# A change to a kernel

A Trainium2 kernel in raw Bass. Each change is traced through the code before it is run; then its result is given, and at the end why.

## The inputs

From the reference program:

~~~python
kernel_name = 'mk_lm_tower_d1_tok_ids2048_r4_9b2d18'
~~~

The reference program's inputs, by name, type and shape:

~~~text
x: int32 [64, 128]
L0_tok_base_weight: float32 [32000, 512]
L0_tok_lora_A: float32 [16, 32000]
L0_tok_lora_B: float32 [512, 16]
L0_attn_W_dq: float32 [512, 128]
L0_attn_W_uq: float32 [128, 512]
L0_attn_q_ln_g: float32 [128]
L0_attn_q_ln_b: float32 [128]
L0_attn_W_dkv: float32 [512, 128]
L0_attn_W_ukv: float32 [128, 1024]
L0_attn_kv_ln_g: float32 [128]
L0_attn_kv_ln_b: float32 [128]
L0_attn_W_o: float32 [512, 512]
L0_ffn_sw1: float32 [256, 512]
L0_ffn_swg: float32 [256, 512]
L0_ffn_sw2: float32 [512, 256]
L0_ffn_rw1: float32 [16, 256, 128]
L0_ffn_rwg: float32 [16, 256, 128]
L0_ffn_rw2: float32 [16, 128, 256]
L0_ffn_Wg: float32 [16, 512]
L0_ffn_Wdown: float32 [128, 512]
L0_ffn_Wup: float32 [512, 128]
L0_ffn_biases: float32 [16]
~~~

## The kernel

This version passes the check below. Parts that the changes do not touch are left out, as marked.

~~~python
import concourse.bass as bass
from concourse import mybir
from contextlib import ExitStack
F32 = mybir.dt.float32
F32R = mybir.dt.float32r
BF16 = mybir.dt.bfloat16
I32 = mybir.dt.int32
ALU = mybir.AluOpType
ACT = mybir.ActivationFunctionType
AX = mybir.AxisListType
P = 128
D = 512
DC = D // P
VOCAB, RANK = 32000, 16
HEADS = 16
DH = D // HEADS
HPC = P // DH
SEQS = 64
TILES = 4
TOK = TILES * P
GROUPS = SEQS // TILES
EPS = 1e-5
RSQRT_MAGIC = 0x5F3759DF
NEWTON_OPS = 4 + 3 * 4
MASKED = -1e30
W_DQKV = 0
W_UQ = W_DQKV + DC * 256
W_UK = W_UQ + D
W_UV = W_UK + D
W_O = W_UV + D
W_ATTN = W_O + DC * D
W_PIECES = (slice(0, W_UQ), slice(W_UQ, W_O), slice(W_O, W_ATTN))
def at_least(engine, semaphore, value):
    if not (isinstance(value, int) and value <= 0):
        engine.wait_ge(semaphore, value)
def wait_alone(engine, semaphore, value, passed):
    if not (isinstance(value, int) and value <= 0):
        engine.wait_ge(semaphore, value)
        engine.sem_inc(passed, 1)
def rsqrt_seed(dve, step, base, var, v, nhalf, bits, y):
    dve.tensor_scalar(v, var, EPS, None, ALU.add).then_inc(step, 1)
    dve.tensor_scalar(nhalf, var, EPS, -0.5, ALU.add, ALU.mult).then_inc(step, 1)
    dve.wait_ge(step, base + 1)
    dve.tensor_scalar(bits, v.bitcast(I32), 1, None, ALU.logical_shift_right).then_inc(step, 1)
    dve.wait_ge(step, base + 3)
    dve.tensor_scalar(y.bitcast(I32), bits, -1, RSQRT_MAGIC, ALU.mult, ALU.add).then_inc(step, 1)
def rsqrt_steps(pool, step, base, nhalf, t, y, passed, steps=range(3)):
    for k in steps:
        pool.wait_ge(step, base + 4 + 4 * k)
        pool.tensor_tensor(t, nhalf, y, ALU.mult).then_inc(step, 1)
        pool.wait_ge(step, base + 5 + 4 * k)
        pool.tensor_tensor(t, t, y, ALU.mult).then_inc(step, 1)
        wait_alone(pool, step, base + 6 + 4 * k, passed)
        pool.tensor_scalar(t, t, 1.5, None, ALU.add).then_inc(step, 1)
        pool.wait_ge(step, base + 7 + 4 * k)
        pool.tensor_tensor(y, y, t, ALU.mult).then_inc(step, 1)
def shift_of(pool, done, count, mean, y, t, shift, passed):
    pool.tensor_tensor(t, mean, y, ALU.mult).then_inc(done, 1)
    wait_alone(pool, done, 2 * count + 1, passed)
    pool.tensor_scalar(shift, t, -1.0, None, ALU.mult).then_inc(done, 1)
SLOTS = TILES * DC
INV_LAG, NORM_LAG, T_LAG, PV_LAG = 1, 1, 2, 4
MIDWAY = {1: (("art", 1), ("h", 0), ("h", 1)), 2: (("h", 2), ("v", 0)), 3: (("h", 3), ("q", 2)),
          4: (("v", 2),), 5: (("v", 3),), 7: (("out", 0), ("xt", 3)), 8: (("out", 1),),
          9: (("out", 2),), 14: (("k", 0),)}
END = {0: (("k", 1), ("art", 0)), 1: (("q", 1),), 2: (("v", 1),), 3: (("k", 2),),
       5: (("xt", 0), ("xt", 1)), 6: (("xt", 2),), 7: (("wd", 0), ("wd", 1)),
       9: (("q", 3), ("k", 3)), 10: (("out", 3),), 11: (("ct", 0), ("ct", 1)), 15: (("q", 0),)}
FRONT = ("art", "h", "xt", "wd", "ct")
STATS_AT, NORM_AT, C_NORM_AT = (2, 3), 5, 10
O_HI_AT = {11: 0, 14: 1, 0: 2, 4: 3}
O_LO_AT = {11: 0, 15: 1, 1: 2, 4: 3}
GATHER_AT, RSTD_AT, C_RSTD_AT = 5, 4, 9
INVERT_FIRST = (2, 4, 5, 7, 8, 9, 10, 11, 12, 14, 15)
ON_DVE = (("art", 1), ("q", 0), ("v", 1), ("v", 3))
K_ON_DVE = (2, 3, 1, 2)
SOON, LATER = ("k", "h", "ct", "v", "q", "art", "xt", "wd"), ("out",)
DRAINS = 2
def is_turn(n, which):
    return isinstance(n, int) and n == which
def has_part(n, part, i):
    if part == "out":
        return not (is_turn(n, -1) or is_turn(n, 0))
    if part in FRONT or (part in "qk" and i == 0):
        return not (is_turn(n, GROUPS - 1) or is_turn(n, GROUPS))
    return not (is_turn(n, -1) or is_turn(n, GROUPS))
def uses_of(n):
    return [use for step in range(SLOTS) for use in MIDWAY.get(step, ()) + END.get(step, ())
            if has_part(n, *use)]
def place(n, part, i):
    k = uses_of(n).index((part, i))
    start, first = len(uses_of(-1)), len(uses_of(0))
    each = len(uses_of(1))
    if is_turn(n, -1):
        before = 0
    elif is_turn(n, 0):
        before = start // 2
    elif is_turn(n, GROUPS):
        before = (start + first + each * (GROUPS - 2) + len(uses_of(GROUPS - 1))) // 2
    else:
        before = (each // 2) * n + (start + first - each) // 2
    return k % 2, before + k // 2
def attention_phase(nc, table, tok, lora_b, w_attn, ln, h2):
    with ExitStack() as ctx:
        def sb(name, shape, dt):
            return ctx.enter_context(nc.sbuf_tensor(name, shape, dt))
        def pb(name, shape, dt):
            return ctx.enter_context(nc.psum_tensor(name, shape, dt))
        def sem(name):
            return ctx.enter_context(nc.semaphore(name))
        ident = sb("ident", [P, P], F32)
        ident_r = sb("ident_r", [P, P], F32R)
        ident_b = sb("ident_b", [P, P], BF16)
        mask = sb("mask", [P, HPC, P], BF16)
        gains = sb("gains", [P, 4], F32)
        w_hi = sb("w_hi", [P, W_ATTN], F32R)
        w_lo = sb("w_lo", [P, W_ATTN], F32R)
        lora_raw = sb("lora_raw", [3 * RANK, D], F32)
        lora_hi = sb("lora_hi", [3 * RANK, D], F32R)
        lora_lo = sb("lora_lo", [3 * RANK, D], F32R)
        tok_raw = sb("tok_raw", [P, SEQS], I32)
        tok_neg = sb("tok_neg", [P, SEQS], I32)
        tok_fix = sb("tok_fix", [P, SEQS], I32)
        tok_now = sb("tok_now", [P, TILES], I32)
        gath = sb("gath", [P, TILES, D + RANK], F32)
        ar = sb("ar", [P, TILES, P], F32R)
        arT = sb("arT", [3 * RANK, TOK], F32R)
        h = sb("h", [P, TILES, D], F32)
        res_next = sb("res_next", [P, TILES, D], F32)
        res = sb("res", [P, TILES, D], F32)
        stats = sb("stats", [P, TILES, 6], F32)
        moments = sb("moments", [P, TILES, 2], F32)
        cstats = sb("cstats", [P, 2 * TILES, 6], F32)
        cmoments = sb("cmoments", [P, 2 * TILES, 2], F32)
        nw = sb("nw", [P, 5, 2 * TILES], F32)
        xn = sb("xn", [P, TILES, D], F32)
        xT_hi = sb("xT_hi", [P, DC, TOK], F32R)
        xT_lo = sb("xT_lo", [P, DC, TOK], F32R)
        c = sb("c", [P, TILES, 256], F32)
        cT = sb("cT", [P, 2, TOK], F32)
        cT_hi = sb("cT_hi", [P, 2, TOK], F32R)
        cT_lo = sb("cT_lo", [P, 2, TOK], F32R)
        qT = sb("qT", [P, DC, TOK], F32)
        k_diag = sb("k_diag", [P, DC, TILES, HPC, P], F32)
        raw = k_diag[:, :, :, :, :].rearrange("p a b c d -> p (a b c d)")[:, 0:W_ATTN]
        v = sb("v", [P, TILES, D], F32)
        probs = sb("probs", [P, 4, HPC, P], F32)
        nmax = sb("nmax", [P, 4, HPC], F32)
        total = sb("total", [P, 4, HPC], F32)
        inv = sb("inv", [P, 4, HPC], F32)
        pT = sb("pT", [P, 2, HPC * P], F32)
        oT_hi = sb("oT_hi", [P, DC, TOK], F32R)
        oT_lo = sb("oT_lo", [P, DC, TOK], F32R)
        ps_s = pb("ps_s", [P, 2, HPC, P], F32)
        ps_t = pb("ps_t", [P, 2, HPC * P], F32)
        ps_o = pb("ps_o", [P, 2, TOK], F32)
        work = pb("work", [P, 2, 512], F32)
        loaded = sem("loaded")
        w_loaded = [sem(f"w_loaded{i}") for i in range(len(W_PIECES))]
        lora_loaded = sem("lora_loaded")
        tok_loaded = sem("tok_loaded")
        consts = sem("consts")
        ident_done = sem("ident_done")
        ident_conv = sem("ident_conv")
        w_hi_done = sem("w_hi_done")
        w_lo_done = sem("w_lo_done")
        k_zeroed = sem("k_zeroed")
        lora_split = sem("lora_split")
        lora_placed = sem("lora_placed")
        tok_step = sem("tok_step")
        tok_picked = sem("tok_picked")
        gathered = [sem(f"gathered{t}") for t in range(TILES)]
        ar_zeroed = sem("ar_zeroed")
        ar_split = sem("ar_split")
        work_full = [sem(f"work_full{b}") for b in range(2)]
        work_free = [sem(f"work_free{b}") for b in range(2)]
        h_stats = sem("h_stats")
        h_moments = sem("h_moments")
        newton = sem("newton")
        xn_done = sem("xn_done")
        xT_hi_done = sem("xT_hi_done")
        c_stats = sem("c_stats")
        c_moments = sem("c_moments")
        cT_hi_done = sem("cT_hi_done")
        c_done = sem("c_done")
        cT_done = sem("cT_done")
        scores_full = sem("scores_full")
        max_done = sem("max_done")
        exp_done = sem("exp_done")
        inv_done = sem("inv_done")
        probs_done = sem("probs_done")
        pT_full = sem("pT_full")
        pT_done = sem("pT_done")
        o_full = sem("o_full")
        oT_hi_done = sem("oT_hi_done")
        oT_lo_done = sem("oT_lo_done")
        res_kept = [sem(f"res_kept{t}") for t in range(TILES)]
        res_loaded = [sem(f"res_loaded{t}") for t in range(TILES)]
        stored = [sem(f"stored{t}") for t in range(TILES)]
        dve_passed = sem("dve_passed")
        pool_passed = sem("pool_passed")
        sp_passed = sem("sp_passed")
        block = ctx.enter_context(nc.Block())
        def full(engine, n, part, i):
            bank, before = place(n, part, i)
            engine.wait_ge(work_full[bank], before + 1)
        def empty(engine, n, part, i):
            bank, before = place(n, part, i)
            at_least(engine, work_free[bank], DRAINS * before)
        def drained(engine, n, part, i):
            bank, before = place(n, part, i)
            engine.wait_ge(work_free[bank], DRAINS * (before + 1))
        def bank_of(n, part, i):
            return work[:, place(n, part, i)[0], :]
        def was_read(instruction, n, part, i, drains=DRAINS):
            instruction.then_inc(work_free[place(n, part, i)[0]], drains)
        def slots_of(n):
            return range(0 if is_turn(n, -1) or is_turn(n, GROUPS) else SLOTS)
        def has_slot(n, slot):
            if slot < 0:
                return not (is_turn(n, -1) or is_turn(n, 0))
            return slot in slots_of(n)
        @block.sync
        def _(sp):
# ... lines 225 to 231 left out
            sp.dma_start(lora_hi[RANK:2 * RANK, :].bitcast(F32),
                         lora_lo[RANK:2 * RANK, :].bitcast(F32)).then_inc(lora_placed, 16)
            def turn(n):
                if has_part(n, "out", 0):
                    for t in range(TILES):
                        bank, before = place(n, "out", t)
                        wait_alone(sp, work_free[bank], DRAINS * (before + 1), sp_passed)
                        sp.dma_start(h2[bass.ds((n - 1) * TOK + t * P, P), :],
                                     res[:, t, :]).then_inc(stored[t], 16)
                if slots_of(n):
                    for t in range(TILES):
                        wait_alone(sp, stored[t], 16 * n, sp_passed)
                        wait_alone(sp, res_kept[t], 16 * (n + 1), sp_passed)
                        sp.dma_start(res[:, t, :], res_next[:, t, :]).then_inc(res_loaded[t], 16)
                if has_part(n, "h", 0):
                    for t in range(TILES):
                        bank, before = place(n, "h", t)
                        wait_alone(sp, work_free[bank], DRAINS * (before + 1), sp_passed)
                        wait_alone(sp, res_loaded[t], 16 * (n + 1), sp_passed)
                        sp.dma_start(res_next[:, t, :], h[:, t, :]).then_inc(res_kept[t], 16)
            turn(-1)
            turn(0)
            with sp.Fori(1, GROUPS - 1) as n:
                turn(n)
            turn(GROUPS - 1)
            turn(GROUPS)
            for t in range(TILES):
                sp.wait_ge(stored[t], 16 * GROUPS)
        @block.gpsimd
        def _(pool):
# ... lines 262 to 278 left out
            def wait_gathered(g):
                for t in range(TILES):
                    pool.wait_ge(gathered[t], 16 * (g + 1))
            def newton_of(base, n):
                rsqrt_steps(pool, newton, base, nw[:, 1, 0:n], nw[:, 3, 0:n], nw[:, 4, 0:n],
                            pool_passed)
            def normalise_probs(n, s):
                pool.wait_ge(inv_done, SLOTS * n + s + 1)
                pool.tensor_tensor(probs[:, s % 4, :, :], probs[:, s % 4, :, :],
                                   inv[:, s % 4, :].rearrange("p (h o) -> p h o", o=1).to_broadcast([P, HPC, P]),
                                   ALU.mult).then_inc(probs_done, 1)
            def turn(n):
                ahead = has_part(n, "h", 0)
                for step in range(SLOTS):
                    if has_slot(n, step - NORM_LAG):
                        normalise_probs(n, step - NORM_LAG)
                    if step == GATHER_AT and ahead and not is_turn(n, GROUPS - 2):
                        wait_gathered(n + 1)
                        drained(pool, n, "h", TILES - 1)
                        gather(n + 2)
                        if is_turn(n, -1):
                            pool.wait_ge(w_lo_done, len(W_PIECES))
                            pool.memset(k_diag[:, :, :, :, :], 0.0).then_inc(k_zeroed, 1)
                    if step == RSTD_AT and ahead:
                        newton_of(2 * NEWTON_OPS * (n + 1), TILES)
                    if step == C_RSTD_AT and ahead:
                        newton_of(2 * NEWTON_OPS * (n + 1) + NEWTON_OPS, 2 * TILES)
            gather(0)
            turn(-1)
            turn(0)
            with pool.Fori(1, GROUPS - 2) as n:
                turn(n)
            for n in range(GROUPS - 2, GROUPS + 1):
                turn(n)
        @block.tensor
        def _(pe):
            def split_matmul(out, lhs, rhs, first, last):
                (a_hi, a_lo), (b_hi, b_lo) = lhs, rhs
                pe.matmul(out, a_hi, b_hi, start=first, stop=False)
                pe.matmul(out, a_hi, b_lo, start=False, stop=False)
                return pe.matmul(out, a_lo, b_hi, start=False, stop=last)
            def wts(col, n):
                return w_hi[:, col:col + n], w_lo[:, col:col + n]
            def pair(hi, lo, i, lo_, hi_):
                return hi[:, i, lo_:hi_], lo[:, i, lo_:hi_]
            def ar_turn(n, j):
                if j == 0:
                    pe.wait_ge(ar_split, 3 * (n + 2))
                bank = bank_of(n, "art", j)
                for t in (2 * j, 2 * j + 1):
                    mm = pe.transpose(bank[:, (t % 2) * P:(t % 2 + 1) * P].bitcast(F32R),
                                      ar[:, t, :], ident_r[:, :])
                return mm
            def embed(n, t):
                if t % 2 == 0:
                    drained(pe, n, "art", t // 2)
                return pe.matmul(bank_of(n, "h", t), arT[:, t * P:(t + 1) * P], lora_hi[:, :],
                                 start=True, stop=True)
            def x_turn(n, t):
                pe.wait_ge(xn_done, TILES * (n + 1) + t + 1)
                bank = bank_of(n, "xt", t)
                for m in range(DC):
                    mm = pe.transpose(bank[:, m * P:(m + 1) * P], xn[:, t, m * P:(m + 1) * P],
                                      ident[:, :])
                return mm
            def down(n, j):
                bank = bank_of(n, "wd", j)
                for t in (2 * j, 2 * j + 1):
                    drained(pe, n, "xt", t)
                    for m in range(DC):
                        mm = split_matmul(bank[:, (t % 2) * 256:(t % 2 + 1) * 256],
# ... lines 350 to 352 left out
            def c_turn(n, j):
                pe.wait_ge(c_done, n + 2)
                bank = bank_of(n, "ct", j)
                for t in range(TILES):
                    mm = pe.transpose(bank[:, t * P:(t + 1) * P], c[:, t, j * P:(j + 1) * P],
                                      ident[:, :])
                return mm
            def up(n, part, i):
                if i == 0 and part != "v":
                    drained(pe, n, "ct", int(part == "k"))
                if part == "v":
                    a, b = pair(cT_hi, cT_lo, 1, i * P, (i + 1) * P), wts(W_UV, D)
# ... lines 365 to 368 left out
            def out_proj(n, t):
                pe.wait_ge(oT_lo_done, DC * n)
                for m in range(DC):
                    mm = split_matmul(bank_of(n, "out", t), pair(oT_hi, oT_lo, m, t * P, (t + 1) * P),
                                      wts(W_O + m * D, D), m == 0, m == DC - 1)
                return mm
# ... lines 375 to 384 left out
            def probs_turn(n, s):
                pe.wait_ge(probs_done, SLOTS * n + s + 1)
                at_least(pe, pT_done, SLOTS * n + s - 1)
                for j in range(HPC):
                    mm = pe.transpose(ps_t[:, s % 2, j * P:(j + 1) * P], probs[:, s % 4, j, :], ident[:, :])
                mm.then_inc(pT_full, 1)
# ... lines 391 to 403 left out
            def work_on(n, uses):
                for part, i in uses:
                    if has_part(n, part, i):
                        empty(pe, n, part, i)
                        if part == "art":
                            mm = ar_turn(n, i)
                        elif part == "h":
                            mm = embed(n, i)
                        elif part == "xt":
                            mm = x_turn(n, i)
                        elif part == "wd":
                            mm = down(n, i)
                        elif part == "ct":
                            mm = c_turn(n, i)
                        elif part == "out":
# ... lines 419 to 421 left out
                        mm.then_inc(work_full[place(n, part, i)[0]], 1)
            def turn(n):
                for step in range(SLOTS):
                    if step > 0 and has_slot(n, step):
                        scores(n, step)
                    work_on(n, MIDWAY.get(step, ()))
                    if has_slot(n, step - T_LAG):
                        probs_turn(n, step - T_LAG)
                    if has_slot(n, step - PV_LAG):
                        heads_out(n, step - PV_LAG)
                    if step == 0 and has_slot(n, 0):
                        scores(n, 0)
                    work_on(n, END.get(step, ()))
            pe.wait_ge(ident_conv, 2)
            pe.wait_ge(lora_placed, 16)
            pe.wait_ge(w_lo_done, len(W_PIECES))
            turn(-1)
            turn(0)
            with pe.Fori(1, GROUPS - 1) as n:
                turn(n)
            turn(GROUPS - 1)
            turn(GROUPS)
        @block.scalar
        def _(act):
            def ar_copy(n, j):
                was_read(act.activation(arT[:, 2 * j * P:(2 * j + 2) * P],
                                        bank_of(n, "art", j)[0:3 * RANK, 0:2 * P], ACT.Copy), n, "art", j)
            def x_hi(n, t):
                act.activation(xT_hi[:, :, t * P:(t + 1) * P],
                               bank_of(n, "xt", t).rearrange("p (m k) -> p m k", m=DC),
                               ACT.Copy).then_inc(xT_hi_done, 1)
            def c_hi(n, j):
                if j == 0:
                    full(act, n, "ct", j)
                else:
                    act.wait_ge(cT_done, 2 * (n + 1) + 1)
                act.activation(cT_hi[:, j, :], bank_of(n, "ct", j), ACT.Identity,
                               scale=gains[:, 2 * j:2 * j + 1],
                               bias=gains[:, 2 * j + 1:2 * j + 2]).then_inc(cT_hi_done, 1)
            def c_copy(n, j):
                was_read(act.activation(c[:, 2 * j:2 * j + 2, :].rearrange("p t k -> p (t k)"),
                                        bank_of(n, "wd", j), ACT.Copy), n, "wd", j)
            def q_copy(n, i):
                was_read(act.activation(qT[:, i, :], bank_of(n, "q", i), ACT.Copy, scale=DH ** -0.5),
                         n, "q", i)
            def k_copy(n, i):
                if is_turn(n, -1):
                    act.wait_ge(k_zeroed, 1)
                for j in range(K_ON_DVE[i], HPC):
# ... lines 471 to 474 left out
            def v_copy(n, t):
                was_read(act.activation(v[:, t, :], bank_of(n, "v", t), ACT.Copy), n, "v", t)
# ... lines 477 to 483 left out
            def pT_copy(n, s):
                act.wait_ge(pT_full, SLOTS * n + s + 1)
                at_least(act, o_full, SLOTS * n + s - 1)
                act.activation(pT[:, s % 2, :], ps_t[:, s % 2, :], ACT.Copy).then_inc(pT_done, 1)
            def o_hi(n, m):
                if m == 0 and has_part(n, "out", TILES - 1):
                    full(act, n, "out", TILES - 1)
                act.wait_ge(o_full, SLOTS * (n - (m >= 2)) + TILES * (m + 1))
                act.activation(oT_hi[:, m, :], ps_o[:, m % 2, :], ACT.Copy).then_inc(oT_hi_done, 1)
            def read_work(n, uses):
                for part, i in uses:
                    if part == "ct" and has_part(n, part, i):
                        c_hi(n, i)
                    elif (has_part(n, part, i) and part in ("art", "xt", "wd", "q", "k", "v")
                          and (part, i) not in ON_DVE):
                        full(act, n, part, i)
                        if part == "art":
                            ar_copy(n, i)
                        elif part == "xt":
                            x_hi(n, i)
                        elif part == "wd":
                            c_copy(n, i)
                        elif part == "q":
                            q_copy(n, i)
                        elif part == "k":
                            k_copy(n, i)
                        else:
                            v_copy(n, i)
            def turn(n):
                if not is_turn(n, -1):
                    read_work(n - 1, END[SLOTS - 1])
                for step in range(SLOTS):
                    if step > 0:
                        read_work(n, END.get(step - 1, ()))
                    if step in O_HI_AT and has_slot(n, 0 if O_HI_AT[step] < 2 else -1):
                        o_hi(n, O_HI_AT[step])
                    if has_slot(n, step):
                        exps(n, step)
                    read_work(n, MIDWAY.get(step, ()))
                    if has_slot(n, step - T_LAG):
                        pT_copy(n, step - T_LAG)
# ... lines 525 to 527 left out
            act.wait_ge(loaded, 16)
            turn(-1)
            turn(0)
            with act.Fori(1, GROUPS - 1) as n:
                turn(n)
            turn(GROUPS - 1)
            turn(GROUPS)
        @block.vector
        def _(dve):
            def split_ar(g):
                for t in range(TILES):
                    dve.wait_ge(gathered[t], 16 * (g + 1))
                dve.tensor_copy(ar[:, :, 0:RANK], gath[:, :, D:D + RANK]).then_inc(ar_split, 1)
                dve.tensor_copy(ar[:, :, RANK:2 * RANK], gath[:, :, D:D + RANK]).then_inc(ar_split, 1)
                dve.wait_ge(ar_split, 3 * g + 1)
                dve.tensor_tensor(ar[:, :, 2 * RANK:3 * RANK], gath[:, :, D:D + RANK],
                                  ar[:, :, 0:RANK].bitcast(F32), ALU.subtract).then_inc(ar_split, 1)
            def h_add(n, t):
                full(dve, n, "h", t)
                at_least(dve, res_kept[t], 16 * (n + 1))
                was_read(dve.tensor_tensor(h[:, t, :], gath[:, t, 0:D], bank_of(n, "h", t), ALU.add),
                         n, "h", t)
            def h_stat(n, t):
                drained(dve, n, "h", t)
                dve.bn_stats(stats[:, t, :], h[:, t, :]).then_inc(h_stats, 1)
            def h_moment(g):
                for t in range(TILES):
                    wait_alone(dve, h_stats, TILES * g + t + 1, dve_passed)
                    dve.bn_aggr(moments[:, t, :], stats[:, t, :]).then_inc(h_moments, 1)
            def seed_of(base, var, n):
                rsqrt_seed(dve, newton, base, var, nw[:, 0, 0:n], nw[:, 1, 0:n],
                           nw[:, 2, 0:n].bitcast(I32), nw[:, 4, 0:n])
            def h_seed(g):
                dve.wait_ge(h_moments, TILES * (g + 1))
                seed_of(2 * NEWTON_OPS * g, moments[:, :, 1], TILES)
            def c_seed(g):
                dve.wait_ge(c_moments, 2 * TILES * (g + 1))
                seed_of(2 * NEWTON_OPS * g + NEWTON_OPS, cmoments[:, :, 1], 2 * TILES)
            def normalise(g):
                dve.wait_ge(newton, 2 * NEWTON_OPS * g + NEWTON_OPS)
                for t in range(TILES):
                    dve.tensor_scalar(xn[:, t, :], h[:, t, :], moments[:, t, 0:1], nw[:, 4, t:t + 1],
                                      ALU.subtract, ALU.mult).then_inc(xn_done, 1)
            def x_lo(n, t):
                dve.wait_ge(xT_hi_done, TILES * (n + 1) + t + 1)
                was_read(dve.tensor_tensor(xT_lo[:, :, t * P:(t + 1) * P],
                                           bank_of(n, "xt", t).rearrange("p (m k) -> p m k", m=DC),
                                           xT_hi[:, :, t * P:(t + 1) * P].bitcast(F32),
                                           ALU.subtract), n, "xt", t)
            def c_moment(n, j):
                drained(dve, n, "wd", j)
                for i in range(4):
                    dve.bn_stats(cstats[:, 4 * j + i, :],
                                 c[:, 2 * j + i // 2, (i % 2) * P:(i % 2 + 1) * P]).then_inc(c_stats, 1)
                for i in range(4):
                    wait_alone(dve, c_stats, 8 * (n + 1) + 4 * j + i + 1, dve_passed)
                    dve.bn_aggr(cmoments[:, 4 * j + i, :], cstats[:, 4 * j + i, :]).then_inc(c_moments, 1)
            def c_norm(n):
                dve.wait_ge(newton, 2 * NEWTON_OPS * (n + 2))
                for a in range(2 * TILES):
                    part = c[:, a // 2, (a % 2) * P:(a % 2 + 1) * P]
                    op = dve.tensor_scalar(part, part, cmoments[:, a, 0:1], nw[:, 4, a:a + 1],
                                           ALU.subtract, ALU.mult)
                op.then_inc(c_done, 1)
            def c_gain(n, j):
                if j == 1:
                    full(dve, n, "ct", j)
                else:
                    dve.wait_ge(cT_hi_done, 2 * (n + 1) + 1)
                dve.tensor_scalar(cT[:, j, :], bank_of(n, "ct", j), gains[:, 2 * j:2 * j + 1],
                                  gains[:, 2 * j + 1:2 * j + 2], ALU.mult, ALU.add).then_inc(cT_done, 1)
            def c_lo(n, j):
                dve.wait_ge(cT_done, 2 * (n + 1) + 2)
                dve.wait_ge(cT_hi_done, 2 * (n + 1) + j + 1)
                was_read(dve.tensor_tensor(cT_lo[:, j, :], cT[:, j, :], cT_hi[:, j, :].bitcast(F32),
                                           ALU.subtract), n, "ct", j)
            def v_copy(n, t):
                was_read(dve.tensor_copy(v[:, t, :], bank_of(n, "v", t)), n, "v", t)
            def q_copy(n, i):
                was_read(dve.tensor_scalar(qT[:, i, :], bank_of(n, "q", i), DH ** -0.5, None, ALU.mult),
                         n, "q", i)
            def ar_copy(n, j):
                was_read(dve.tensor_copy(arT[:, 2 * j * P:(2 * j + 2) * P],
                                         bank_of(n, "art", j)[0:3 * RANK, 0:2 * P]), n, "art", j)
            def k_copy(n, i):
                full(dve, n, "k", i)
                if is_turn(n, -1):
                    dve.wait_ge(k_zeroed, 1)
                for j in range(K_ON_DVE[i]):
                    op = dve.tensor_copy(k_diag[j * DH:(j + 1) * DH, i, :, j, :],
                                         bank_of(n, "k", i)[j * DH:(j + 1) * DH, :].rearrange("p (t k) -> p t k", t=TILES))
                was_read(op, n, "k", i, 1)
            def add_out(n, t):
                dve.wait_ge(res_loaded[t], 16 * n)
                full(dve, n, "out", t)
                was_read(dve.tensor_tensor(res[:, t, :], res[:, t, :], bank_of(n, "out", t), ALU.add),
                         n, "out", t)
            def row_max(g, s):
                dve.wait_ge(scores_full, SLOTS * g + s + 1)
                dve.tensor_reduce(nmax[:, s % 4, :], ps_s[:, s % 2, :, :], AX.X, ALU.max,
                                  negate=True).then_inc(max_done, 1)
            def invert_total(n, s):
                dve.wait_ge(exp_done, SLOTS * n + s + 1)
                dve.reciprocal(inv[:, s % 4, :], total[:, s % 4, :]).then_inc(inv_done, 1)
            def o_lo(n, m):
                dve.wait_ge(oT_hi_done, DC * (n - (m >= 2)) + m + 1)
                dve.tensor_tensor(oT_lo[:, m, :], ps_o[:, m % 2, :], oT_hi[:, m, :].bitcast(F32),
                                  ALU.subtract).then_inc(oT_lo_done, 1)
            def read_work(n, uses, parts):
                for part, i in uses:
                    if has_part(n, part, i) and part in parts:
                        if part == "k":
                            k_copy(n, i)
                        elif part == "out":
                            add_out(n, i)
                        elif part == "h":
                            h_add(n, i)
                        elif (part, i) in ON_DVE:
                            full(dve, n, part, i)
                            if part == "v":
                                v_copy(n, i)
                            elif part == "q":
                                q_copy(n, i)
                            else:
                                ar_copy(n, i)
                        elif part == "xt":
                            x_lo(n, i)
                        elif part == "wd":
                            c_moment(n, i)
                            if i == 1:
                                c_seed(n + 1)
                        elif part == "ct":
                            c_gain(n, 1 - i)
            def turn(n):
                ahead = has_part(n, "h", 0)
                for step in range(SLOTS):
                    if step in INVERT_FIRST and has_slot(n, step - INV_LAG):
                        invert_total(n, step - INV_LAG)
                    if step > 0:
                        read_work(n, END.get(step - 1, ()), SOON)
                    elif not is_turn(n, -1):
                        read_work(n - 1, END[SLOTS - 1], SOON + LATER)
                    if has_slot(n, step):
                        row_max(n, step)
                    read_work(n, MIDWAY.get(step, ()), SOON + LATER)
                    read_work(n, END.get(step - 1, ()), LATER)
                    if ahead and step == C_NORM_AT:
                        c_norm(n)
                    if step not in INVERT_FIRST and has_slot(n, step - INV_LAG):
                        invert_total(n, step - INV_LAG)
                    if step in O_LO_AT and has_slot(n, 0 if O_LO_AT[step] < 2 else -1):
                        o_lo(n, O_LO_AT[step])
                    if ahead:
                        if step == 0:
                            split_ar(n + 1)
                        if step in STATS_AT:
                            h_stat(n, 2 * STATS_AT.index(step))
                            h_stat(n, 2 * STATS_AT.index(step) + 1)
                        if step == STATS_AT[1]:
                            h_moment(n + 1)
                            h_seed(n + 1)
                        if step == NORM_AT:
                            normalise(n + 1)
                        if ("ct", 0) in END.get(step - 1, ()):
                            c_lo(n, 0)
                            c_lo(n, 1)
            dve.memset(ar[:, :, :].bitcast(F32), 0.0).then_inc(ar_zeroed, 1)
            dve.wait_ge(tok_loaded, 16)
            dve.tensor_scalar(tok_neg[:, :], tok_raw[:, :], 0, VOCAB, ALU.is_lt, ALU.mult).then_inc(tok_step, 1)
            dve.wait_ge(tok_step, 1)
            dve.tensor_tensor(tok_fix[:, :], tok_raw[:, :], tok_neg[:, :], ALU.add).then_inc(tok_step, 1)
            dve.wait_ge(tok_step, 2)
            dve.tensor_scalar(tok_fix[:, :], tok_fix[:, :], 0, VOCAB - 1, ALU.max, ALU.min).then_inc(tok_step, 2)
            dve.wait_ge(ar_zeroed, 1)
            dve.wait_ge(lora_loaded, 48)
            dve.tensor_copy(lora_hi[:, :], lora_raw[:, :]).then_inc(lora_split, 1)
            dve.wait_ge(lora_split, 1)
            dve.tensor_tensor(lora_lo[:, :], lora_raw[:, :], lora_hi[:, :].bitcast(F32),
                              ALU.subtract).then_inc(lora_split, 1)
            dve.wait_ge(ident_done, 2)
            dve.tensor_copy(ident_r[:, :], ident[:, :]).then_inc(ident_conv, 1)
            dve.tensor_copy(ident_b[:, :], ident[:, :]).then_inc(ident_conv, 1)
            for i, cols in enumerate(W_PIECES):
                dve.wait_ge(w_hi_done, i + 1)
                dve.tensor_tensor(w_lo[:, cols], raw[:, cols], w_hi[:, cols].bitcast(F32),
                                  ALU.subtract).then_inc(w_lo_done, 1)
            dve.wait_ge(loaded, 16)
            turn(-1)
            turn(0)
            with dve.Fori(1, GROUPS - 1) as n:
                turn(n)
            turn(GROUPS - 1)
            turn(GROUPS)
LAT, HID, EXPERTS, TOP = 128, 256, 16, 8
HC = HID // P
ROUTE_SCALE = 2.5
TAKEN = -1e30
F_DOWN = 0
F_S1 = F_DOWN + DC * LAT
F_SG = F_S1 + DC * HID
F_S2 = F_SG + DC * HID
F_UP = F_S2 + HC * D
F_EXP = F_UP + D
E_COLS = 2 * HID + HC * LAT
W_FFN = F_EXP + EXPERTS * E_COLS
PIECE = 1024
PIECES = W_FFN // PIECE
EARLY_PIECES = PIECES // 2
V_XT, V_LOGITS, V_XL, V_LT, V_WT, V_OUT = 0, 4, 5, 6, 7, 8
TURN_USES = 12
FIRST_USES = 8
UNITS = 2 * EXPERTS
ALL_UNITS = UNITS + HC
Y_LAG = 3
F_STATS, F_MOMENTS, F_SEED, F_RSTD, F_SHIFT, F_XN, F_XT = (
    (3, 5, 7, 9), 10, 11, (12, 13, 14), 15, (17, 18, 19, 20), (20, 23, 26, 29))
F_SPLIT = range(2, 2 + 2 * (PIECES - EARLY_PIECES), 2)
def ffn_phase(nc, h2, w_ffn, w_gate, biases, w_rows, out):
    with ExitStack() as ctx:
        def sb(name, shape, dt):
            return ctx.enter_context(nc.sbuf_tensor(name, shape, dt))
        def pb(name, shape, dt):
            return ctx.enter_context(nc.psum_tensor(name, shape, dt))
        def sem(name):
            return ctx.enter_context(nc.semaphore(name))
        f_hi = sb("f_hi", [P, W_FFN], F32R)
        f_lo = sb("f_lo", [P, W_FFN], F32R)
        fident = sb("fident", [P, P], F32)
        gate_raw = sb("gate_raw", [P, DC, EXPERTS], F32)
        gate = sb("gate", [P, DC, P], F32R)
        bias = sb("bias", [P, EXPERTS], F32)
        x = sb("x", [P, TILES, D], F32)
        res = sb("fres", [P, TILES, D], F32)
        stats = sb("fstats", [P, TILES, 6], F32)
        moments = sb("fmoments", [P, TILES, 2], F32)
        nw = sb("fnw", [P, 5, TILES], F32)
        shift = sb("shift", [P, TILES], F32)
        xT_hi = sb("fxT_hi", [P, DC, TOK], F32R)
        xT_lo = sb("fxT_lo", [P, DC, TOK], F32R)
        xl_hi = sb("xl_hi", [P, TOK], F32R)
        xl_lo = sb("xl_lo", [P, TOK], F32R)
        sh_hi = sb("sh_hi", [P, HC, TOK], F32R)
        sh_lo = sb("sh_lo", [P, HC, TOK], F32R)
        square = sb("square", [P, 2, TOK], F32)
        t = sb("t", [P, 2, TOK], F32)
        t_hi = sb("t_hi", [P, 2, TOK], F32R)
        t_lo = sb("t_lo", [P, 2, TOK], F32R)
        acc_hi, acc_lo = t_hi[:, 0, :], t_lo[:, 0, :]
        logits = sb("logits", [2 * EXPERTS, TOK], F32)
        route = sb("route", [P, 6, TILES, EXPERTS], F32)
        top = sb("top", [P, TILES, TOP], F32)
        wsum = sb("wsum", [P, 2, TILES], F32)
        weights = sb("weights", [P, TILES, 2 * EXPERTS], F32)
        wT = sb("wT", [EXPERTS, TOK], F32)
        w_all = sb("w_all", [P, 2, TOK], F32)
        ps_g = pb("ps_g", [P, 2, TOK], F32)
        ps_u = pb("ps_u", [P, 2, TOK], F32)
        ps_y = pb("ps_y", [P, TOK], F32)
        work = pb("fwork", [P, 2, 512], F32)
        s_piece = [sem(f"piece{i}") for i in range(PIECES)]
        piece_hi = sem("piece_hi")
        piece_lo = sem("piece_lo")
        small_loaded = sem("small_loaded")
        f_zeroed = sem("f_zeroed")
        f_ident = sem("f_ident")
        small_step = sem("small_step")
        x_loaded = sem("x_loaded")
        fres_loaded = sem("fres_loaded")
        work_full = [sem(f"fwork_full{b}") for b in range(2)]
        work_free = [sem(f"fwork_free{b}") for b in range(2)]
        x_stats = sem("x_stats")
        x_moments = sem("x_moments")
        newton = sem("fnewton")
        pool_passed = sem("fpool_passed")
        shift_done = sem("shift_done")
        x_done = sem("x_done")
        xT_hi_done = sem("fxT_hi_done")
        xl_hi_done = sem("xl_hi_done")
        lt_done = sem("lt_done")
        sig_done = sem("sig_done")
        route_step = sem("route_step")
        g_full = sem("g_full")
        u_full = sem("u_full")
        relu_done = sem("relu_done")
        square_done = sem("square_done")
        t1_done = sem("t1_done")
        t_done = sem("t_done")
        t_hi_done = sem("t_hi_done")
        t_lo_done = sem("t_lo_done")
        rows_stored = sem("rows_stored")
        w_spread = [sem(f"w_spread{b}") for b in range(2)]
        y_done = sem("y_done")
        acc_hi_done = sem("acc_hi_done")
        acc_lo_done = sem("acc_lo_done")
        out_stored = sem("out_stored")
        dve_passed = sem("fdve_passed")
        sp_passed = sem("fsp_passed")
        pe_passed = sem("fpe_passed")
        ROUTE_OPS = 2 + 2 * TILES + 5
        block = ctx.enter_context(nc.Block())
        def piece(weights, i):
            return weights[:, i * PIECE:(i + 1) * PIECE]
        def staged(i):
            if i in (2, 3):
                return (square, t)[i - 2][:, :, :].rearrange("p b k -> p (b k)")
            return res[:, :, :].rearrange("p t d -> p (t d)")[:, (i % 2) * PIECE:(i % 2 + 1) * PIECE]
        def full(engine, half, k):
            engine.wait_ge(work_full[k % 2], half + k // 2 + 1)
        def empty(engine, half, k):
            at_least(engine, work_free[k % 2], half + k // 2)
        def drained(engine, half, k):
            engine.wait_ge(work_free[k % 2], half + k // 2 + 1)
        def front_half(g):
            if isinstance(g, int) and g == 0:
                return 0
            return (TURN_USES // 2) * (g - 1) + FIRST_USES // 2
        def out_half(g):
            return (TURN_USES // 2) * g + FIRST_USES // 2
        def out_use(g):
            return 0 if isinstance(g, int) and g == GROUPS - 1 else V_OUT
        @block.sync
        def _(sp):
            sp.dma_start(gate_raw[:, :, :], w_gate).then_inc(small_loaded, 16)
            sp.dma_start(bias[:, :], biases).then_inc(small_loaded, 16)
            def wait_drained(half, k):
                wait_alone(sp, work_free[k % 2], half + k // 2 + 1, sp_passed)
            def load_x(g, before):
                if before is not None:
                    wait_drained(front_half(before), V_XT + 2)
                    wait_drained(front_half(before), V_XT + 3)
                sp.dma_start(x[:, :, :], h2[bass.ds(g * TOK, TOK), :].rearrange(
                    "(t p) d -> p t d", p=P)).then_inc(x_loaded, 16)
            def load_res(g):
                wait_alone(sp, out_stored, 16 * TILES * g, sp_passed)
                sp.dma_start(res[:, :, :], h2[bass.ds(g * TOK, TOK), :].rearrange(
                    "(t p) d -> p t d", p=P)).then_inc(fres_loaded, 16)
            def store(g):
                for i in range(TILES):
                    wait_drained(out_half(g), out_use(g) + i)
                    sp.dma_start(out[bass.ds(g * TOK + i * P, P), :], res[:, i, :]).then_inc(out_stored, 16)
            def load_piece(i):
                if i >= 4:
                    sp.wait_ge(piece_lo, 1 + (i - 4 if i < 6 else i - 2))
                sp.dma_start(staged(i), piece(w_ffn, i)).then_inc(s_piece[i], 16)
            def store_rows(g):
                wait_drained(front_half(g), V_WT)
                sp.dma_start(w_rows[bass.ds(g * EXPERTS, EXPERTS), :], wT[:, :]).then_inc(rows_stored, 16)
            def spread(g, e):
                if e == 0:
                    wait_alone(sp, rows_stored, 16 * (g + 1), sp_passed)
                wait_alone(sp, t_done, UNITS * g + HC * (e - 1), sp_passed)
                sp.dma_start(w_all[:, e % 2, :], w_rows[bass.ds(g * EXPERTS + e, 1), :].to_broadcast(
                    [P, TOK])).then_inc(w_spread[e % 2], 16)
# ... lines 881 to 886 left out
            def group(g, more):
                if more:
                    load_x(g + 1, g)
                first = isinstance(g, int) and g == 0
                if not first:
                    load_res(g)
                for e in range(2, EXPERTS):
# ... lines 894 to 904 left out
            group(0, True)
            with sp.Fori(1, GROUPS - 1) as g:
                group(g, True)
            group(GROUPS - 1, False)
            sp.wait_ge(out_stored, 16 * TILES * GROUPS)
        @block.gpsimd
        def _(pool):
# ... lines 912 to 915 left out
            def hidden_lo(g, j):
                pool.wait_ge(t_hi_done, ALL_UNITS * g + j + 1)
                lo, hi = (sh_lo[:, j, :], sh_hi[:, j, :]) if j < HC else (t_lo[:, j % 2, :], t_hi[:, j % 2, :])
                pool.tensor_tensor(lo, t[:, j % 2, :], hi.bitcast(F32), ALU.subtract).then_inc(t_lo_done, 1)
            def group(g):
                for j in range(ALL_UNITS):
                    hidden_lo(g, j)
            group(0)
            with pool.Fori(1, GROUPS) as g:
                group(g)
        @block.tensor
        def _(pe):
            def split_matmul(o, lhs, rhs, first, last):
                (a_hi, a_lo), (b_hi, b_lo) = lhs, rhs
                pe.matmul(o, a_hi, b_hi, start=first, stop=False)
                pe.matmul(o, a_hi, b_lo, start=False, stop=False)
                return pe.matmul(o, a_lo, b_hi, start=False, stop=last)
            def wts(col, n):
                return f_hi[:, col:col + n], f_lo[:, col:col + n]
            def xs(m):
                return xT_hi[:, m, :], xT_lo[:, m, :]
# ... lines 937 to 952 left out
            def to_latent(g, half):
                empty(pe, half, V_XL)
                for m in range(DC):
                    mm = split_matmul(work[:, V_XL % 2, :], wts(F_DOWN + m * LAT, LAT), xs(m),
                                      m == 0, m == DC - 1)
                mm.then_inc(work_full[V_XL % 2], 1)
# ... lines 959 to 1034 left out
            def piece_of(col):
                return -(-col // PIECE)
# ... lines 1037 to 1048 left out
            group(0, True)
            with pe.Fori(1, GROUPS - 1) as g:
                group(g, True)
            group(GROUPS - 1, False)
        @block.scalar
        def _(act):
            def normalise(g, i):
                act.wait_ge(shift_done, 2 * (g + 1))
                act.activation(x[:, i, :], x[:, i, :], ACT.Identity, scale=nw[:, 4, i:i + 1],
                               bias=shift[:, i:i + 1]).then_inc(x_done, 1)
            def x_hi(g, half, i):
                full(act, half, V_XT + i)
                act.activation(xT_hi[:, :, i * P:(i + 1) * P],
                               work[:, i % 2, :].rearrange("p (m k) -> p m k", m=DC),
                               ACT.Copy).then_inc(xT_hi_done, 1)
            def logits_copy(g, half):
                full(act, half, V_LOGITS)
                act.activation(logits[:, :], work[0:2 * EXPERTS, V_LOGITS % 2, :],
                               ACT.Copy).then_inc(work_free[V_LOGITS % 2], 1)
            def latent_hi(g, half):
                full(act, half, V_XL)
                act.activation(xl_hi[:, :], work[:, V_XL % 2, :], ACT.Copy).then_inc(xl_hi_done, 1)
            def logits_back(g, half):
                full(act, half, V_LT)
                act.activation(weights[:, :, :],
                               work[:, V_LT % 2, 0:TILES * 2 * EXPERTS].rearrange("p (t e) -> p t e", t=TILES),
                               ACT.Copy).then_inc(work_free[V_LT % 2], 1)
            def sigmoid(g):
                act.wait_ge(route_step, ROUTE_OPS * g + 1)
                act.activation(route[:, 1, :, :], route[:, 0, :, :], ACT.Sigmoid).then_inc(sig_done, 1)
            def weights_copy(g, half):
                k = V_WT
                full(act, half, k)
                act.activation(wT[:, :], work[0:EXPERTS, k % 2, :], ACT.Copy).then_inc(work_free[k % 2], 1)
            def squares(g, j):
                n = ALL_UNITS * g + j
                act.wait_ge(g_full, n + 1)
                at_least(act, t1_done, n - 1)
                act.activation(square[:, j % 2, :], ps_g[:, j % 2, :], ACT.Relu).then_inc(relu_done, 1)
            def squares_end(g, j):
                act.wait_ge(relu_done, ALL_UNITS * g + j + 1)
                act.activation(square[:, j % 2, :], square[:, j % 2, :], ACT.Square).then_inc(square_done, 1)
            def hidden_hi(g, j):
                n = ALL_UNITS * g + j
                if j < HC:
                    if not (isinstance(g, int) and g == 0):
                        full(act, out_half(g - 1), out_use(g - 1) + TILES - 1)
                    act.wait_ge(t1_done, n + 1)
# ... lines 1097 to 1102 left out
            def sum_hi(g):
                act.wait_ge(y_done, UNITS * (g + 1))
                act.activation(acc_hi, ps_y[:, :], ACT.Copy).then_inc(acc_hi_done, 1)
            def split(i):
                act.wait_ge(s_piece[i], 16)
                act.activation(piece(f_hi, i), staged(i), ACT.Copy).then_inc(piece_hi, 1)
# ... lines 1109 to 1156 left out
            group(0, True)
            with act.Fori(1, GROUPS - 1) as g:
                group(g, True)
            group(GROUPS - 1, False)
        @block.vector
        def _(dve):
# ... lines 1163 to 1170 left out
            def x_seed(g):
                dve.wait_ge(x_moments, TILES * (g + 1))
                rsqrt_seed(dve, newton, NEWTON_OPS * g, moments[:, :, 1], nw[:, 0, :], nw[:, 1, :],
                           nw[:, 2, :].bitcast(I32), nw[:, 4, :])
            def x_rstd(g, k):
                rsqrt_steps(dve, newton, NEWTON_OPS * g, nw[:, 1, :], nw[:, 3, :], nw[:, 4, :],
                            dve_passed, (k,))
            def x_shift(g):
                dve.wait_ge(newton, NEWTON_OPS * (g + 1))
                at_least(dve, x_done, TILES * g)
                shift_of(dve, shift_done, g, moments[:, :, 0], nw[:, 4, :], nw[:, 3, :], shift[:, :],
                         dve_passed)
# ... lines 1183 to 1188 left out
            def latent_lo(g, half):
                dve.wait_ge(xl_hi_done, g + 1)
                dve.tensor_tensor(xl_lo[:, :], work[:, V_XL % 2, :], xl_hi[:, :].bitcast(F32),
                                  ALU.subtract).then_inc(work_free[V_XL % 2], 1)
# ... lines 1193 to 1195 left out
                def did(op):
                    op.then_inc(route_step, 1)
                    count[0] += 1
                def done(n):
                    dve.wait_ge(route_step, base + n)
# ... lines 1201 to 1233 left out
            def weigh(g, j):
                dve.wait_ge(t1_done, ALL_UNITS * g + j + 1)
                e = (j - HC) // HC
                dve.wait_ge(w_spread[e % 2], 16 * ((EXPERTS // 2) * g + e // 2 + 1))
                dve.tensor_tensor(t[:, j % 2, :], t[:, j % 2, :], w_all[:, e % 2, :], ALU.mult).then_inc(t_done, 1)
            def sum_lo(g):
                dve.wait_ge(acc_hi_done, g + 1)
                dve.tensor_tensor(acc_lo, ps_y[:, :], acc_hi.bitcast(F32),
                                  ALU.subtract).then_inc(acc_lo_done, 1)
# ... lines 1243 to 1249 left out
            def split(i):
                dve.wait_ge(piece_hi, i + 1)
                dve.tensor_tensor(piece(f_lo, i), staged(i), piece(f_hi, i).bitcast(F32),
                                  ALU.subtract).then_inc(piece_lo, 1)
# ... lines 1254 to 1309 left out
            group(0, True)
            with dve.Fori(1, GROUPS - 1) as g:
                group(g, True)
            group(GROUPS - 1, False)
_F = "L0_ffn_"
_A = "L0_attn_"
def _chunks(w):
    return w.reshape(w.shape[0] // P, P, w.shape[1]).transpose(1, 0, 2).reshape(P, -1)
def build(nc, table, tok, lora_b, w_attn, ln, w_ffn, w_gate, biases, out):
    h2 = nc.dram_tensor("h2", [GROUPS * TOK, D], F32, kind="Internal").ap()
    attention_phase(nc, table, tok, lora_b, w_attn, ln, h2)
    w_rows = nc.dram_tensor("w_rows", [GROUPS * EXPERTS, TOK], F32, kind="Internal").ap()
    ffn_phase(nc, h2, w_ffn, w_gate, biases, w_rows, out)
def kernel(**inputs):
    import numpy as np
    import concourse.bacc as bacc
    from concourse.bass_utils import run_bass_kernel_spmd
    a = {k: np.asarray(v) for k, v in inputs.items()}
# ... lines 1328 to 1346 left out
    for name, array in laid_out.items():
        array = np.ascontiguousarray(array)
        arrays["in_" + name] = array
        args.append(nc.dram_tensor("in_" + name, array.shape, mybir.dt.from_np(array.dtype),
                                   kind="ExternalInput").ap())
    out = nc.dram_tensor("out_0", (SEQS * P, D), F32, kind="ExternalOutput").ap()
# ... lines 1353 to 1356 left out
~~~

## The check

Each version is built for the chip and then run in the instruction-level simulator with its race detector on. The run must end, and the outputs must be finite and agree with the reference within bounds. A version can fail by a data race, a semaphore race, a deadlock, NaN or inf, wrong values, a read of memory that it has not written, or a refusal by the build. The simulator fills memory that was never written with NaN and refuses most reads of bytes that still belong to an earlier tile.

## Change 1, to the kernel above

~~~diff
--- before.py
+++ after.py
@@ -60,17 +60,17 @@
     pool.tensor_scalar(shift, t, -1.0, None, ALU.mult).then_inc(done, 1)
 SLOTS = TILES * DC
 INV_LAG, NORM_LAG, T_LAG, PV_LAG = 1, 1, 2, 4
-MIDWAY = {1: (("art", 1), ("h", 0), ("h", 1)), 2: (("h", 2), ("v", 0)), 3: (("h", 3), ("q", 2)),
-          4: (("v", 2),), 5: (("v", 3),), 7: (("out", 0), ("xt", 3)), 8: (("out", 1),),
-          9: (("out", 2),), 14: (("k", 0),)}
-END = {0: (("k", 1), ("art", 0)), 1: (("q", 1),), 2: (("v", 1),), 3: (("k", 2),),
-       5: (("xt", 0), ("xt", 1)), 6: (("xt", 2),), 7: (("wd", 0), ("wd", 1)),
-       9: (("q", 3), ("k", 3)), 10: (("out", 3),), 11: (("ct", 0), ("ct", 1)), 15: (("q", 0),)}
+MIDWAY = {0: (("art", 0), ("art", 1)), 1: (("h", 1),), 2: (("v", 0), ("h", 3)), 3: (("q", 2),),
+          4: (("v", 2),), 5: (("v", 3),), 6: (("xt", 0), ("xt", 1)), 7: (("out", 1),),
+          9: (("out", 2),), 10: (("k", 3),), 14: (("k", 0),)}
+END = {0: (("k", 1), ("h", 0)), 1: (("q", 1), ("h", 2)), 2: (("v", 1),), 3: (("k", 2),),
+       5: (("out", 0),), 6: (("xt", 2), ("xt", 3)), 7: (("wd", 0),), 8: (("wd", 1),),
+       9: (("q", 3),), 10: (("out", 3),), 12: (("ct", 0), ("ct", 1)), 15: (("q", 0),)}
 FRONT = ("art", "h", "xt", "wd", "ct")
-STATS_AT, NORM_AT, C_NORM_AT = (2, 3), 5, 10
+STATS_AT, NORM_AT, C_NORM_AT, SPLIT_AT = (1, 2), 4, 11, 12
 O_HI_AT = {11: 0, 14: 1, 0: 2, 4: 3}
 O_LO_AT = {11: 0, 15: 1, 1: 2, 4: 3}
-GATHER_AT, RSTD_AT, C_RSTD_AT = 5, 4, 9
+GATHER_AT, RSTD_AT, C_RSTD_AT = 4, 3, 10
 INVERT_FIRST = (2, 4, 5, 7, 8, 9, 10, 11, 12, 14, 15)
 ON_DVE = (("art", 1), ("q", 0), ("v", 1), ("v", 3))
 K_ON_DVE = (2, 3, 1, 2)
@@ -669,8 +669,8 @@
                         read_work(n - 1, END[SLOTS - 1], SOON + LATER)
                     if has_slot(n, step):
                         row_max(n, step)
+                    read_work(n, END.get(step - 1, ()), LATER)
                     read_work(n, MIDWAY.get(step, ()), SOON + LATER)
-                    read_work(n, END.get(step - 1, ()), LATER)
                     if ahead and step == C_NORM_AT:
                         c_norm(n)
                     if step not in INVERT_FIRST and has_slot(n, step - INV_LAG):
@@ -678,8 +678,8 @@
                     if step in O_LO_AT and has_slot(n, 0 if O_LO_AT[step] < 2 else -1):
                         o_lo(n, O_LO_AT[step])
                     if ahead:
-                        if step == 0:
-                            split_ar(n + 1)
+                        if step == SPLIT_AT and not is_turn(n, GROUPS - 2):
+                            split_ar(n + 2)
                         if step in STATS_AT:
                             h_stat(n, 2 * STATS_AT.index(step))
                             h_stat(n, 2 * STATS_AT.index(step) + 1)
@@ -712,12 +712,13 @@
                 dve.tensor_tensor(w_lo[:, cols], raw[:, cols], w_hi[:, cols].bitcast(F32),
                                   ALU.subtract).then_inc(w_lo_done, 1)
             dve.wait_ge(loaded, 16)
+            split_ar(0)
             turn(-1)
             turn(0)
-            with dve.Fori(1, GROUPS - 1) as n:
+            with dve.Fori(1, GROUPS - 2) as n:
                 turn(n)
-            turn(GROUPS - 1)
-            turn(GROUPS)
+            for n in range(GROUPS - 2, GROUPS + 1):
+                turn(n)
 LAT, HID, EXPERTS, TOP = 128, 256, 16, 8
 HC = HID // P
 ROUTE_SCALE = 2.5
~~~

### Trace

1. Hunks in order.
 - MIDWAY/END: art0 and art1 move to step 0 midway. The h uses move to 0 end, 1 mid, 1 end and 2 mid. out0 goes to 5 end, xt0/xt1 to 6 mid, xt2/xt3 to 6 end, wd0 to 7 end, wd1 to 8 end, k3 to 10 mid, ct0/ct1 to 12 end. This touches the `work` banks, `work_full` and `work_free`.
 - Constants: STATS_AT (1,2), NORM_AT 4, C_NORM_AT 11, SPLIT_AT 12, GATHER_AT 4, RSTD_AT 3, C_RSTD_AT 10. These touch `nw`, `newton`, `gath`.
 - DVE `turn`: the LATER read of END[step-1] now precedes MIDWAY[step].
 - `split_ar(n + 2)` at step 12 except in turn GROUPS-2 (touches `ar`, `ar_split`, `gathered`).
 - `split_ar(0)` comes before turn -1, and the DVE loop ends at GROUPS-2 with turns 14, 15 and 16 unrolled.

2. Is any use lost or doubled? A middle turn gives art0 0, art1 1, k1 2, h0 3, h1 4, q1 5, h2 6, v0 7, h3 8, v1 9, q2 10, k2 11, v2 12, v3 13, out0 14, xt0 15, xt1 16, xt2 17, xt3 18, out1 19, wd0 20, wd1 21, out2 22, q3 23, k3 24, out3 25, ct0 26, ct1 27, k0 28, q0 29: 30 uses, each once. Turn -1 has 16, turn 0 has 26, turn 15 has 14. `place` gives before = 8 for turn 0, 15n+6 in the middle (21 at n=1, equal to (16+26)/2; 216 at n=14; 231 at n=15), and (16+26+420+14)/2 = 238 = 231+7 for turn 16. All turn totals are even, so parities and counts join.

3. Does unrolling turn 14 on DVE alone disagree with PE, ACT and SP, which loop to 14? `has_part(14, ...)` is true for every part, so the integer 14 takes the same `else` branch in `place`. The counts are identical.

4. `ar_split` counts. `split_ar(0)` gives 3, and turn -1's `pe.wait_ge(ar_split, 3 * (n + 2))` asks 3. Turn -1 splits g=1 (to 6), and turn 0 asks 6. The last loop trip, n=13, splits g=15 (to 48), and turn 14 asks 48. Turn 14 skips, and turn 15 has no art. The inner wait `3 * g + 1` matches: 1 for g=0, 46 for g=15.

5. Can the early split overwrite `ar` while PE transposes it? Turn n's art transposes are at PE step 0, the split at DVE step 12. ("art", 1) is in ON_DVE, so DVE has passed `full(dve, n, "art", 1)`. The Trainium skill's PSUM page says matmuls start and complete in program order, so art0's reads have ended as well. `full` on art1 orders the write.

6. Does the split see the right `gath`? Turn n's pool issues `gather(n + 2)` at step 4, and DVE waits `gathered[t]` at 16(n+3) at step 12. The next overwrite, gather(n+3), waits `drained(pool, n + 1, "h", 3)`. That h_add waited on PE's h use, which follows PE's wait on all three `ar_split` increments of group n+2, so both the split's reads and the h_add reads of `gath` are covered. h_add in turn n needs group n+1, which DVE awaited in the preceding split. The pool skips gather in turn 14 exactly where the split is skipped. The body of `gather` is left out; its call and waits match.

7. Start of turn -1: `split_ar(0)` waits for gather(0), and pool issues that before its turns. DVE has already issued the token fixes ahead of it and waited for `ar_zeroed`. No circular wait appears in the printed part.

8. Bank reuse near step 0. PE art0 needs the previous k0 drained (step 14) and art1 needs q0 drained (DVE reads it first at step 0, before row_max(0)). PE then does probs_turn(14), whose inverse was taken first at DVE step 15, heads_out(12), and scores(0). DVE's row_max(0) waits on scores(0), which needs no art drain by the printed order. Then k1 needs art0 (ACT, after exps(0)) and h0 needs art1 (DVE, after row_max(0)). Bodies of scores and heads_out are left out.

9. The h chain. DVE step 1: k1, h0, row_max(1), h1, then stats of h0 and h1. PE step 1: scores(1), h1 (bank 0 after k1), then q1 after h0, h2 after h1. DVE step 2: h2, row_max(2), h3, stats of h2 and h3, moments, seed. `embed` waits art0 at h0 and art1 at h2, so each `arT` half is filled before use. `res_kept[t]` at 16(n+1) comes from SP's turn n-1, whose last inputs are out drains at step 11 of that turn and DMAs; it cannot depend on turn n's h.

10. Could xt1 block? Use 16 shares bank 0 with out0, use 14. PE step 6 issues scores(6), xt0, xt1. DVE step 6 does row_max(6), then out0 through the moved LATER read, then x_lo of xt0 and xt1. With MIDWAY first, xt1 would have starved; the reordered lines remove that. xt0 needs v3 (use 13), read by DVE at step 5. ACT's x_hi follows exps(6), which needs only row_max(6) in the visible chain. out_proj's oT_lo 4n is met by o_lo(3) at DVE step 4.

11. Later uses: xt2 after xt0, xt3 after xt1, out1 after xt2 (DVE reads xt2/xt3 at the head of step 7), wd0 after xt3, wd1 after out1, out2 after wd0, q3 after wd1, k3 after out2, out3 after q3, ct0 after k3, ct1 after out3, k0 after ct0. For the last, DVE's `c_lo` runs at step 13 because `("ct", 0) in END.get(12)`. All drains come at or before the step where PE needs them. ACT o_hi(0) at step 11 waits out3, issued at PE step 10.

12. Shared `nw` and `newton`. h_seed is at DVE step 2, pool at step 3 (after probs 2, whose inverse is DVE step 3), normalise at DVE step 4. c_seed follows wd1 at DVE step 9, pool at step 10 after inv 9 (taken first at DVE step 10), c_norm at step 11, PE ct at step 12. The next h_seed comes after c_norm's wait on the full newton count, so nothing that Pool's Newton steps still read is overwritten early; c_norm's own reads of `nw` are covered by `c_done`, PE's ct transposes and DVE's `full` on ct. xn is ready for xt at step 6.

13. Does moving k3 or ct break operands? k3 reads cT at PE step 10 and ct rewrites cT after PE step 12; ACT and DVE both wait on ct uses issued later than k3. k3 is before scores(12), whose own waits are left out. v uses keep their steps, so v0 (step 2) still follows heads_out(12) at step 0.

14. Collisions in PSUM: ct0/ct1 are on banks 0/1 in every turn (26/27, 22/23, 12/13), so the cross reading by c_hi(0) and c_gain(1) stays on separate banks. They swap only after `cT_hi_done` and `cT_done`.

15. Turn 16: outs are uses 0 to 3 at 238. DVE reads out0 at step 6, then out1, out2, out3 in order; `ahead` is false, so no split occurs.

16. Weighing: no fault is found. The riskiest new access is the DVE write of `ar` at step 12 for group n+2, closed by `full` on art1 and by PE's `ar_split` wait. The riskiest wait is xt1 behind out0, closed by the LATER read placed ahead of MIDWAY. The remaining doubt lies in unseen waits in scores and gather. The forecast is a pass.

Verdict before the run: it passes the check (chance of passing: 90 in 100).

### Result

The version passed the check. It also gave the right result on a Trainium2 chip.

## Why change 1 passed

A near version deadlocked:

~~~text
DeadlockException: Deadlock detected!
simulate(): machine quiescent with 7 timeline(s) still parked — deadlock:
  Core 0: PE waits for ACT, ACT waits for PE.
  The program has branches, so an instruction said to be still to come may never run.
  Core 0: PE is stuck at I-1550 (RegisterAlu, just before kernel.py:341): work_free0 (Sem124) is 56 and must be >= 58. ACT I-2551 (Activation, kernel.py:447) adds 2 on each pass of its loop, and ACT is stuck in that loop at I-2657; 39 more instructions would add to it.
[cut]
~~~

From that version to this one:

~~~diff
--- before.py
+++ after.py
@@ -670,6 +670,6 @@
                     if has_slot(n, step):
                         row_max(n, step)
+                    read_work(n, END.get(step - 1, ()), LATER)
                     read_work(n, MIDWAY.get(step, ()), SOON + LATER)
-                    read_work(n, END.get(step - 1, ()), LATER)
                     if ahead and step == C_NORM_AT:
                         c_norm(n)
~~~

The riskiest place is `work` bank 0 at step 6. In turn 1, `("out", 0)` is use 14 with 21+7 = 28 uses before it. `("xt", 1)` is use 16 with 21+8 = 29 before it, so PE's `empty` needs 2·29 = 58.

In the near version DVE ran `MIDWAY` before the `LATER` read. `x_lo` of xt1 waits for `xT_hi_done`, which ACT gives only after PE has filled xt1. PE cannot fill xt1 until out0 is drained, and `add_out` came after `x_lo` on DVE. The message fits exactly: `work_free0` "is 56 and must be >= 58", where 56 is the 28 earlier uses and the missing 2 are out0's. It names only PE and ACT in the part shown, so DVE's place in the ring is inferred from the code. Turn 0 has no "out" use, so turn 1 is the first that can stick.

Here `read_work(n, END.get(step - 1, ()), LATER)` stands before the `MIDWAY` read, so out0 is drained before DVE waits on xt0 or xt1. The rule comes from the code: an engine that drains a bank's earlier use must do so before it waits on the next fill of that bank.

The trace in hindsight. Step 10 decided it: it found xt1 on bank 0 behind out0 and closed it by the moved `LATER` read. The near run bears out its "would have starved". Step 14 is false in "in every turn": turns 15 and 16 have no ct use. The banks it gives for the other turns recount correctly (26/27, 22/23, 12/13). Steps 8, 10 and 13 leaned on left-out bodies of scores, heads_out and exps, and step 6 on gather. The pass settles those doubts for the simulator, and the reported chip result was right too.

To carry over. When uses of a two-bank ring are reordered, compare each reader engine's order with the producer's fill order, and check that it drains a bank's earlier use before it waits on that bank's next fill, starting with the first turn in which both uses exist.
